# A change to a kernel

A Trainium2 kernel in raw Bass. Each change is traced through the code before it is run; then its result is given, and at the end why.

## The inputs

From the reference program:

~~~python
kernel_name = 'mk_sandwich_d1_jaxref_r4_061a62'
~~~

The reference program's inputs, by name, type and shape:

~~~text
L0_attn_hidden_states: float32 [2, 1024, 512]
L0_attn_w_qkv: float32 [512, 1536]
L0_attn_b_qkv: float32 [1536]
L0_attn_w_proj: float32 [512, 512]
L0_attn_b_proj: float32 [512]
L0_ffn_gate_w: float32 [8, 512]
L0_ffn_w1: float32 [8, 352, 512]
L0_ffn_w2: float32 [8, 512, 352]
L0_ffn_w3: float32 [8, 352, 512]
L0_ffn_sw1: float32 [352, 512]
L0_ffn_sw2: float32 [512, 352]
L0_ffn_sw3: float32 [352, 512]
L0_ffn_expert_bias: float32 [8]
~~~

## The kernel

This version passes the check below. Parts that the changes do not touch are left out, as marked.

~~~python
import math
from contextlib import ExitStack
import numpy as np
import concourse.bass as bass
from concourse import mybir
F32 = mybir.dt.float32
F32R = mybir.dt.float32r
BF16 = mybir.dt.bfloat16
U32 = mybir.dt.uint32
ALU = mybir.AluOpType
ACT = mybir.ActivationFunctionType
P = 128
B, S, D = 2, 1024, 512
HEADS, HD = 16, 32
GROUPS = HEADS // 4
STEPS = B * GROUPS
DC = D // P
CH = 512
HALVES = S // CH
CHUNKS = B * HALVES
TT = CH // P
QT = S // P
HID = 352
MT = 3
MROWS = [128, 128, HID - 256]
E = 8
EPS = 1e-5
MASKED = -1e30
QMID = 256
def slopes():
    start = 2.0 ** (-2.0 ** (-(math.log2(HEADS) - 3)))
    return np.array([start * start ** i for i in range(HEADS)], np.float32)
def constants():
    p = np.arange(P)[:, None].astype(np.float32)
    c = np.arange(S)[None, :].astype(np.float32) - (S - P)
    rel = np.where(c <= p, HD * (c - p), MASKED).astype(np.float32)
    pos_key = (P * (np.arange(8)[None, :] - 4) + p - QMID).astype(np.float32)
    pos_query = (-HD * (P * (np.arange(QT)[None, :] % 4) + p - QMID)).astype(np.float32)
    sel = np.zeros((E, E, P), np.float32)
    for e in range(E):
        sel[e, e, :] = 1.0
    k, q = np.arange(P)[:, None], np.arange(P)[None, :]
    return {
        "rel": rel,
        "pos": np.concatenate([pos_key, pos_query], 1),
        "slopes": np.broadcast_to(slopes().reshape(GROUPS, 1, 4), (GROUPS, P, 4)).copy(),
        "ident": np.eye(P, dtype=np.float32),
        "future": np.where(k > q, np.float32(MASKED), np.float32(0)),
        "sel": sel.reshape(E, E * P),
        "iota": np.broadcast_to(np.arange(E, dtype=np.float32), (P, E)).copy(),
    }
class Chain:
    def __init__(self, sem, per_turn):
        self.sem, self.per_turn, self.n, self.base = sem, per_turn, 0, 0
    def turn(self, index):
        assert self.n in (0, self.per_turn), self.n
        self.base, self.n = index * self.per_turn, 0
    def post(self, ins):
        ins.then_inc(self.sem, 1)
        self.n += 1
    @property
    def count(self):
        return self.base + self.n
    def link(self, eng, ins):
        self.post(ins)
        eng.wait_ge(self.sem, self.count)
SCORE_UNITS = [(pair, qc, j) for pair in range(2) for qc in range(2) for j in range(4 * qc + 4)]
MAX_UNITS = [(h, i) for h in range(4) for i in range(QT)]
NS, NM = len(SCORE_UNITS), len(MAX_UNITS)
MAX_BY = 20
def max_units_at(v):
    return range(NM * v // MAX_BY, NM * (v + 1) // MAX_BY) if v < MAX_BY else range(0)
def group_of(v):
    pair, qc, _ = SCORE_UNITS[v]
    return 2 * pair + qc
GROUP_END = {v: group_of(v) for v in range(NS) if v == NS - 1 or group_of(v + 1) != group_of(v)}
C_UNITS = [("gate",), ("scores",), ("spread", 0)] + [("hidden", -1, m) for m in range(MT)]
for _e in range(E):
    C_UNITS += ([("spread", _e + 1)] if _e + 1 < E else []) + [("hidden", _e, m) for m in range(MT)]
C_SLOT = {u: n % 2 for n, u in enumerate(C_UNITS)}
C_TURN = {u: sum(1 for w in C_UNITS[:n] if C_SLOT[w] == n % 2) for n, u in enumerate(C_UNITS)}
C_TURNS = [sum(1 for u in C_UNITS if C_SLOT[u] == s) for s in range(2)]
A_CHAIN = 3
C_CHAIN = 18
def build(nc, x_in, wqkv, bqk, bv, wp, bp, gate, w1, w3, w2, sw1, sw3, sw2, eb,
          rel, pos, slp_in, ident_in, future_in, sel_in, iota_in, out):
    ctx = ExitStack()
    with ctx:
        def sem(name):
            return ctx.enter_context(nc.semaphore(name))
        def place(stack, name, shape, dt):
            return stack.enter_context(nc.sbuf_tensor(name, shape, dt))
        qk_d = nc.dram_tensor("qk_split", (STEPS, 2, 2, P, S), F32, kind="Internal").ap()
        v_d = nc.dram_tensor("v_rows", (STEPS, S, P), F32, kind="Internal").ap()
        att_d = nc.dram_tensor("attended", (STEPS, P, S), F32, kind="Internal").ap()
        w13r = place(ctx, "w13r", [P, E, 2, DC, HID], BF16)
        w2r = place(ctx, "w2r", [P, E, MT, D], BF16)
        ident = place(ctx, "ident", [P, P], F32)
        identb = place(ctx, "identb", [P, P], BF16)
        future = place(ctx, "future", [P, P], BF16)
        with ExitStack() as a:
            wqkv_hi = place(a, "wqkv_hi", [P, DC, 3 * D], F32R)
            wqkv_lo = place(a, "wqkv_lo", [P, DC, 3 * D], F32R)
            wraw = place(a, "wraw", [P, 2, DC, D], F32)
            x_a = place(a, "x_a", [P, HALVES, TT, D], F32)
            xn_a = place(a, "xn_a", [P, TT, D], F32)
            xT_hi_a = place(a, "xT_hi_a", [P, DC, CH], F32R)
            xT_lo_a = place(a, "xT_lo_a", [P, DC, CH], F32R)
            qk_out = place(a, "qk_out", [P, 4, 2, CH], F32R)
            v_out = place(a, "v_out", [P, 4, D], F32)
            bqk_a = place(a, "bqk_a", [P, 8], F32)
            bv_a = place(a, "bv_a", [P, D], F32)
            st_a = place(a, "st_a", [P, TT, 6], F32)
            mv_a = place(a, "mv_a", [P, TT, 2], F32)
            var_a = place(a, "var_a", [P, TT], F32)
            std_a = place(a, "std_a", [P, TT], F32)
            rstd_a = place(a, "rstd_a", [P, TT], F32)
        with ExitStack() as a:
            q_st = [place(a, f"q_st{n}", [P, 4, S], F32R) for n in range(2)]
            k_st = [place(a, f"k_st{n}", [P, 4, S], F32R) for n in range(2)]
            v_st = [place(a, f"v_st{n}", [P, QT, 4, 2 * HD], F32) for n in range(2)]
            probs = place(a, "probs", [P, 3, 2, CH], F32)
            alibi = place(a, "alibi", [P, 2, S], F32)
            biased = place(a, "biased", [P, 2, S], F32)
            rel_b = place(a, "rel_b", [P, S], F32)
            pos_b = place(a, "pos_b", [P, 16], F32)
            slp = [place(a, f"slp{n}", [P, 4], F32) for n in range(2)]
            key_bias = [place(a, f"key_bias{n}", [P, 4, 8], F32) for n in range(2)]
            rowmax = place(a, "rowmax", [P, 4, QT], F32)
            shift = place(a, "shift", [P, 4, QT], F32)
            shift_hi = place(a, "shift_hi", [4 * QT, P], F32R)
            shift_lo = place(a, "shift_lo", [4 * QT, P], F32R)
            rsum = place(a, "rsum", [P, 2, CH], F32)
            att = [place(a, f"att{n}", [P, S], F32) for n in range(2)]
        with ExitStack() as a:
            wp_c = place(a, "wp_c", [P, DC, D], F32)
            s13_hi = place(a, "s13_hi", [P, 2, DC, HID], F32R)
            s13_lo = place(a, "s13_lo", [P, 2, DC, HID], F32R)
            s2_hi = place(a, "s2_hi", [P, MT, D], F32R)
            s2_lo = place(a, "s2_lo", [P, MT, D], F32R)
            att_c = place(a, "att_c", [P, DC, CH], F32)
            x_c = place(a, "x_c", [P, TT, D], F32)
            y_c = place(a, "y_c", [P, TT, D], F32)
            xT_hi = place(a, "xT_hi", [P, DC, CH], F32R)
            xT_lo = place(a, "xT_lo", [P, DC, CH], F32R)
            xT = place(a, "xT", [P, DC, CH], F32)
            xs = place(a, "xs", [P, 2, DC, CH], BF16)
            gr = place(a, "gr", [P, 2, MT, CH], BF16)
            g_c = place(a, "g_c", [P, MT, CH], F32)
# ... lines 150 to 171 left out
        ps = ctx.enter_context(nc.psum_tensor("ps", [P, 8, 512], F32))
# ... lines 173 to 193 left out
        b_tab = sem("b_tab")
        b_init = sem("b_init")
        b_rows_init = sem("b_rows_init")
        b_in = [[sem(f"b_in{n}{pair}") for pair in range(2)] for n in range(2)]
        b_alibi = sem("b_alibi")
        b_kbias = sem("b_kbias")
# ... lines 200 to 208 left out
        b_pv = sem("b_pv")
        b_rec = sem("b_rec")
        b_att = sem("b_att")
        att_stored = [sem(f"att_stored{n}") for n in range(2)]
        c_w = sem("c_w")
# ... lines 214 to 239 left out
        def wait_alone(eng, sem, value):
            eng.wait_ge(sem, value)
            eng.sem_inc(waited_alone, 1)
        @block.sync
        def _(sp):
            sp.dma_start(ident[:, :], ident_in).then_inc(consts_in, 16)
            wq = wqkv.rearrange("(d p) n -> p d n", p=P)
            def load_x(b, half):
                sp.dma_start(x_a[:, half, :, :],
                             x_in[b, half * CH:(half + 1) * CH, :].rearrange("(t p) n -> p t n", p=P)
                             ).then_inc(ax_in[half], 16)
# ... lines 251 to 259 left out
            with sp.Fori(0, B) as b:
                for half in range(HALVES):
# ... lines 262 to 264 left out
                    for g in range(12):
                        slot = g % 4
                        sp.wait_ge(a_ev, c * 12 + g + 1)
                        if g < 8:
                            sp.dma_start(
                                qk_d[b * GROUPS + g % 4, g // 4, :, :, half * CH:(half + 1) * CH]
                                .rearrange("l p n -> p l n"),
                                qk_out[:, slot, :, :].bitcast(F32)).then_inc(qk_stored[slot], 16)
                        else:
                            row = half * CH + slot * P
                            for hg in range(GROUPS):
                                sp.dma_start(v_d[b * GROUPS + hg, row:row + P, :],
                                             v_out[:, slot, hg * P:(hg + 1) * P]
                                             ).then_inc(v_stored[slot], 16)
            for half in range(HALVES):
                sp.wait_ge(ax_in[half], 16 * (B + 1))
            for s in range(4):
                sp.wait_ge(qk_stored[s], 16 * 2 * CHUNKS)
                sp.wait_ge(v_stored[s], 16 * GROUPS * CHUNKS)
            sp.dma_start(rel_b[:, :], rel).then_inc(b_tab, 16)
            sp.dma_start(pos_b[:, :], pos).then_inc(b_tab, 16)
            def load_pair(it, par, pair):
                if not (isinstance(it, int) and it < 2):
                    sp.wait_ge(b_pv, (it - 2) * NS + (pair + 1) * NS // 2)
                heads = slice(2 * pair, 2 * pair + 2)
                for t, dst, halves in ((0, q_st[par], (0, 1, 0)), (1, k_st[par], (0, 0, 1))):
                    for r, l in enumerate(halves):
                        sp.dma_start(dst[HD * r:HD * (r + 1), heads, :].bitcast(F32),
                                     qk_d[it, t, l, 64 * pair:64 * (pair + 1), :]
                                     .rearrange("(h d) n -> d h n", d=HD)).then_inc(b_in[par][pair], 16)
                for h in range(2 * pair, 2 * pair + 2):
                    sp.dma_start(v_st[par][:, :, h, 0:HD],
                                 v_d[it, :, h * HD:(h + 1) * HD].rearrange("(j p) d -> p j d", p=P)
                                 ).then_inc(b_in[par][pair], 16)
                if pair == 0:
                    sp.dma_start(slp[par][:, :], slp_in[it % GROUPS]).then_inc(b_in[par][0], 16)
            def store_rows(it, par):
                if isinstance(it, int) and it == 0:
                    sp.wait_ge(b_rows_init, 1)
                sp.wait_ge(b_shhi, it + 1)
                sp.dma_start(q_st[par][96:97, :, :].bitcast(F32).rearrange("p h (i n) -> p (h i) n", n=P),
                             shift_hi[:, :].bitcast(F32)).then_inc(b_rows, 16)
                sp.wait_ge(b_shlo, it + 1)
                sp.dma_start(q_st[par][97:98, :, :].bitcast(F32).rearrange("p h (i n) -> p (h i) n", n=P),
                             shift_lo[:, :].bitcast(F32)).then_inc(b_rows, 16)
            def store_att(it, par):
                sp.wait_ge(b_att, 4 * it + 4)
                sp.dma_start(att_d[it], att[par][:, :]).then_inc(att_stored[par], 16)
            def sp_step(it, par, more=True, maxima=True, scores=True):
                if more:
                    load_pair(it + 1, 1 - par, 0)
                if maxima:
                    store_rows(it, par)
                if scores:
                    store_att(it - 1, 1 - par)
                if more:
                    load_pair(it + 1, 1 - par, 1)
            sp.wait_ge(b_init, 1)
            load_pair(0, 0, 0)
            load_pair(0, 0, 1)
            sp_step(0, 0, scores=False)
            sp_step(1, 1)
            with sp.Fori(1, STEPS // 2 - 1) as n:
                sp_step(2 * n, 0)
                sp_step(2 * n + 1, 1)
            sp_step(STEPS - 2, 0)
            sp_step(STEPS - 1, 1, more=False)
            sp_step(STEPS, 0, more=False, maxima=False)
            for n in range(2):
                sp.wait_ge(att_stored[n], 16 * STEPS // 2)
            att_rows = att_d.rearrange("(b g) p n -> b p g n", b=B)
            def load_att(b, half):
                sp.dma_start(att_c[:, :, :], att_rows[b, :, :, half * CH:(half + 1) * CH]
                             ).then_inc(c_att, 16)
            def load_tokens(b, half):
                sp.dma_start(x_c[:, :, :],
                             x_in[b, half * CH:(half + 1) * CH, :].rearrange("(t p) n -> p t n", p=P)
                             ).then_inc(c_x, 16)
            sp.dma_start(wp_c[:, :, :], wp.rearrange("(d p) n -> p d n", p=P)).then_inc(c_w, 16)
            sp.dma_start(bp_c[:, :], bp).then_inc(c_w, 16)
            load_att(0, 0)
            load_tokens(0, 0)
            sp.dma_start(xT[:, :, 0:HID], sw1.rearrange("(d p) n -> p d n", p=P)).then_inc(c_sraw[0], 16)
            sp.dma_start(y_c[:, :, 0:HID], sw3.rearrange("(d p) n -> p d n", p=P)).then_inc(c_sraw[1], 16)
            sp.dma_start(g_c[:, :, :], sw2.rearrange("m p n -> p m n")).then_inc(c_sraw[2], 16)
            sp.dma_start(gate_c[:, :, :], gate).then_inc(c_w, 16)
            sp.dma_start(eb_c[:, :], eb).then_inc(c_w, 16)
            sp.dma_start(iota_c[:, :], iota_in).then_inc(c_w, 16)
            sp.dma_start(sel_c[:, :, :], sel_in).then_inc(c_w, 16)
            with sp.Fori(0, B) as b:
                for half in range(HALVES):
                    c = b * HALVES + half
                    after = (b, 1) if half == 0 else ((b + 1) % B, 0)
                    wait_alone(sp, c_proj, c + 1)
                    load_att(*after)
                    wait_alone(sp, c_out, c + 1)
                    sp.dma_start(out[b, half * CH:(half + 1) * CH, :].rearrange("(t p) n -> p t n", p=P),
                                 y_c[:, :, :]).then_inc(c_stored, 16)
                    load_tokens(*after)
            sp.wait_ge(c_stored, 16 * CHUNKS)
            sp.wait_ge(c_att, 16 * (CHUNKS + 1))
            sp.wait_ge(c_x, 16 * (CHUNKS + 1))
        @block.gpsimd
        def _(pool):
            pool.dma_start(future[:, :], future_in).then_inc(mask_in, 16)
            for e in range(E):
                pool.dma_start(w13r[:, e, 0, :, :], w1[e].rearrange("(d p) n -> p d n", p=P)
                               ).then_inc(routed_in, 16)
                pool.dma_start(w13r[:, e, 1, :, :], w3[e].rearrange("(d p) n -> p d n", p=P)
                               ).then_inc(routed_in, 16)
                pool.dma_start(w2r[:, e, :, :], w2[e].rearrange("m p n -> p m n")
                               ).then_inc(routed_in, 16)
            for s in range(4):
                pool.wait_ge(qk_stored[s], 16 * 2 * CHUNKS)
                pool.wait_ge(v_stored[s], 16 * GROUPS * CHUNKS)
            for n in range(2):
                last = pool.memset(v_st[n][:, :, :, :], 1.0)
            last.then_inc(b_init, 1)
            pool.wait_ge(b_tab, 32)
            def tables(it, par, n):
                pool.wait_ge(b_in[par][0], 9 * 16 * (n + 1))
                if not (isinstance(it, int) and it < 2):
                    wait_alone(pool, b_exp, 2 * NS * (it - 1))
                for h in range(4):
                    last = pool.tensor_scalar(key_bias[par][:, h, :], pos_b[:, 0:8],
                                              slp[par][:, h:h + 1], None, ALU.mult)
                last.then_inc(b_kbias, 1)
                for h in range(4):
                    if not (isinstance(it, int) and it == 0 and h < 2):
                        wait_alone(pool, b_max, (it * 4 + h - 1) * QT)
                    pool.tensor_scalar(alibi[:, h % 2, :], rel_b[:, :], slp[par][:, h:h + 1], None,
                                       ALU.mult).then_inc(b_alibi, 1)
            tables(0, 0, 0)
            pool.wait_ge(b_alibi, 4)
            for n in range(2):
                pool.memset(q_st[n][96:128, :, :].bitcast(F32), 0.0)
                last = pool.memset(k_st[n][96:128, :, :].bitcast(F32), 1.0)
            last.then_inc(b_rows_init, 1)
            pool.wait_ge(b_rows_init, 1)
            tables(1, 1, 0)
            with pool.Fori(1, STEPS // 2) as n:
                tables(2 * n, 0, n)
                tables(2 * n + 1, 1, n)
            pool.wait_ge(routed_in, 16 * 3 * E)
        @block.scalar
        def _(act):
            def split_w(third):
                act.wait_ge(wraw_in[third % 2], 16 * (third // 2 + 1))
                act.copy(wqkv_hi[:, :, third * D:(third + 1) * D], wraw[:, third % 2, :, :]
                         ).then_inc(w_hi_done, 1)
# ... lines 415 to 434 left out
            def exps(it, par, v):
                pair, qc, j = SCORE_UNITS[v]
                q0 = max(P * j, CH * qc)
                width = CH * (qc + 1) - q0
                if v == 0:
                    act.wait_ge(b_kbias, it + 1)
                for e in range(2):
                    act.wait_ge(b_st, (it * NS + v) * 2 + e + 1)
                    if e == 0 and not (v < 3 and isinstance(it, int) and it == 0):
                        act.wait_ge(b_pv, it * NS + (v - 2))
                    act.activation(probs[:, v % 3, e, 0:width], ps[:, 4 + e, 0:width], ACT.Exp,
                                   bias=key_bias[par][:, 2 * pair + e, j - 4 * qc + 4:j - 4 * qc + 5],
                                   scale=1.0 / HD).then_inc(b_exp, 1)
            def shift_rows(it):
                act.wait_ge(b_shT, it + 1)
                if not (isinstance(it, int) and it == 0):
                    act.wait_ge(b_rows, 32 * it)
                act.copy(shift_hi[:, :], ps[0:4 * QT, 0, 0:P]).then_inc(b_shhi, 1)
            def act_step(it, par, maxima=True, scores=True):
                for v in range(NS):
                    if scores:
                        exps(it - 1, 1 - par, v)
                    if v == MAX_BY + 1 and maxima:
                        shift_rows(it)
            act_step(0, 0, scores=False)
# ... lines 460 to 470 left out
            with act.Fori(0, B) as b:
                for half in range(HALVES):
# ... lines 473 to 481 left out
                    for n, u in enumerate(C_UNITS):
                        act.wait_ge(c_use, c * len(C_UNITS) + n + 1)
                        slot = C_SLOT[u]
                        bank = 4 + 2 * slot
                        if u[0] == "gate":
                            act.activation(sc_c[:, :, :],
                                           ps[:, bank, 0:TT * E].rearrange("p (t e) -> p t e", e=E),
                                           ACT.Sigmoid).then_inc(c_free[slot], 1)
                        elif u[0] == "scores":
                            act.copy(scT_c[:, :], ps[0:E, bank, :]).then_inc(c_free[slot], 1)
                        elif u[0] == "hidden":
                            _, e, m = u
# ... lines 494 to 496 left out
                            if prev is not None:
                                act.wait_ge(c_free[C_SLOT[prev]],
                                            c * C_TURNS[C_SLOT[prev]] + C_TURN[prev] + 1)
                            act.activation(silu[0:r, t % 2, :], ps[0:r, bank, :], ACT.Silu
                                           ).then_inc(c_silu, 1)
                        if u == ("hidden", 0, 0):
# ... lines 503 to 509 left out
        def _(dve):
# ... lines 511 to 513 left out
            def norm_a(c, b, half):
# ... lines 515 to 524 left out
                dve.wait_ge(a_std, c + 1)
                ca.link(dve, dve.reciprocal(rstd_a[:, :], std_a[:, :]))
                for t in range(TT):
                    last = dve.tensor_scalar(xn_a[:, t, :], x_a[:, half, t, :], mv_a[:, t, 0:1],
                                             rstd_a[:, t:t + 1], ALU.subtract, ALU.mult)
                last.then_inc(a_xn, 1)
            def split_w(third):
                dve.wait_ge(w_hi_done, third + 1)
                dve.tensor_tensor(wqkv_lo[:, :, third * D:(third + 1) * D], wraw[:, third % 2, :, :],
                                  wqkv_hi[:, :, third * D:(third + 1) * D], ALU.subtract
                                  ).then_inc(w_lo_done, 1)
# ... lines 536 to 540 left out
                    norm_a(c, b, half)
                    for d in range(DC):
                        dve.wait_ge(a_xhi, c * DC + d + 1)
                        dve.tensor_tensor(xT_lo_a[:, d, :], ps[:, d, :], xT_hi_a[:, d, :],
                                          ALU.subtract).then_inc(a_xlo, 1)
                    for g in range(12):
                        slot = g % 4
                        if g < 8:
                            dve.wait_ge(a_hi, c * 8 + g + 1)
                            dve.scalar_tensor_tensor(
                                out=qk_out[:, slot, 1, :], in0=ps[:, 4 + slot, :],
                                scalar=bqk_a[:, g:g + 1], in1=qk_out[:, slot, 0, :],
                                op0=ALU.add, op1=ALU.subtract).then_inc(a_ev, 1)
                        else:
                            dve.wait_ge(a_mm, c * 12 + g + 1)
                            if half:
                                dve.wait_ge(v_stored[slot], 16 * GROUPS * c)
                            dve.tensor_tensor(v_out[:, slot, :], ps[:, 4 + slot, :], bv_a[:, :],
                                              ALU.add).then_inc(a_ev, 1)
                for slot in range(4):
                    dve.wait_ge(v_stored[slot], 16 * GROUPS * HALVES * (b + 1))
            for s in range(4):
                dve.wait_ge(qk_stored[s], 16 * 2 * CHUNKS)
                dve.wait_ge(v_stored[s], 16 * GROUPS * CHUNKS)
            dve.wait_ge(b_tab, 32)
            def row_max(it, u):
                h, i = MAX_UNITS[u]
                width = P * (i + 1)
                if i == 0:
                    dve.wait_ge(b_alibi, it * 4 + h + 1)
                if u == 0 and not (isinstance(it, int) and it == 0):
                    dve.wait_ge(b_shift, it)
                if not (isinstance(it, int) and it == 0 and u < 2):
                    dve.wait_ge(b_max, it * NM + u - 1)
                wait_alone(dve, b_s1, it * NM + u + 1)
                bank = 2 * (u % 2)
                dve.tensor_tensor_reduce(
                    biased[:, u % 2, 0:width],
                    ps[:, bank:bank + 2, :].rearrange("p a b -> p (a b)")[:, 0:width],
                    alibi[:, h % 2, S - width:S], 1.0, -3e38, ALU.add, ALU.max,
                    rowmax[:, h, i:i + 1]).then_inc(b_max, 1)
            def shifts(it, par):
                dve.wait_ge(b_max, it * NM + NM)
                if not (isinstance(it, int) and it == 0):
                    dve.wait_ge(b_shT, it)
                for h in range(4):
                    last = dve.scalar_tensor_tensor(
                        out=shift[:, h, :], in0=pos_b[:, 8:16], scalar=slp[par][:, h:h + 1],
                        in1=rowmax[:, h, :], op0=ALU.mult, op1=ALU.subtract)
                last.then_inc(b_shift, 1)
            def shift_low(it):
                dve.wait_ge(b_shhi, it + 1)
                dve.tensor_tensor(shift_lo[:, :], ps[0:4 * QT, 0, 0:P], shift_hi[:, :], ALU.subtract
                                  ).then_inc(b_shlo, 1)
            def normalise(it, par, v, n):
                g = GROUP_END[v]
                pair, qc = divmod(g, 2)
                bank = 6 + g % 2
                dve.wait_ge(b_pv, it * NS + v + 1)
                if g == 2 and not (isinstance(it, int) and it == 0):
                    dve.wait_ge(att_stored[1 - par], 16 * (n + par))
                if not (isinstance(it, int) and it == 0 and g < 2):
                    dve.wait_ge(b_att, it * 4 + g - 1)
                dve.reciprocal(rsum[:, g % 2, :], ps[:, bank, :]).then_inc(b_rec, 1)
                dve.wait_ge(b_rec, it * 4 + g + 1)
                for e in range(2):
                    h = 2 * pair + e
                    last = dve.tensor_tensor(att[par][HD * h:HD * (h + 1), qc * CH:(qc + 1) * CH],
                                             ps[64 * e:64 * e + HD, bank, :],
                                             rsum[64 * e + HD:64 * e + 2 * HD, g % 2, :], ALU.mult)
                last.then_inc(b_att, 1)
            def dve_step(it, par, n, maxima=True, scores=True):
                for v in range(NS):
                    if maxima:
                        for u in max_units_at(v):
                            row_max(it, u)
                        if v == MAX_BY:
                            shifts(it, par)
                        if v == MAX_BY + 1:
                            shift_low(it)
                    if scores and v - 2 in GROUP_END:
                        normalise(it - 1, 1 - par, v - 2, n)
                if scores:
                    normalise(it - 1, 1 - par, NS - 1, n)
            dve_step(0, 0, 0, scores=False)
            dve_step(1, 1, 0)
            with dve.Fori(1, STEPS // 2) as n:
                dve_step(2 * n, 0, n - 1)
                dve_step(2 * n + 1, 1, n)
            dve_step(STEPS, 0, STEPS // 2 - 1, maxima=False)
            for n in range(2):
                dve.wait_ge(att_stored[n], 16 * STEPS // 2)
            dve.wait_ge(c_shi, 1)
            dve.tensor_tensor(s13_lo[:, 0, :, :], xT[:, :, 0:HID], s13_hi[:, 0, :, :],
                              ALU.subtract).then_inc(c_slo, 1)
            dve.wait_ge(c_shi, 2)
            dve.tensor_tensor(s13_lo[:, 1, :, :], y_c[:, :, 0:HID], s13_hi[:, 1, :, :],
                              ALU.subtract).then_inc(c_slo, 1)
            dve.wait_ge(c_shi, 3)
# ... lines 640 to 643 left out
            def stats(c, k, src):
                for t in range(TT):
                    last = dve.bn_stats(st_c[:, t, :], src(t))
                cc.post(last)
                wait_alone(dve, c_chain, cc.count)
                for t in range(TT):
                    last = dve.bn_aggr(mv_c[:, t, :], st_c[:, t, :])
                cc.link(dve, last)
                dve.tensor_scalar(var_c[:, :], mv_c[:, :, 1], EPS, None, ALU.add).then_inc(c_var, 1)
                dve.wait_ge(c_std, c * 3 + k + 1)
                cc.link(dve, dve.reciprocal(rstd_c[:, :], std_c[:, :]))
            def normed(t, dst, src):
                return dve.tensor_scalar(dst, src, mv_c[:, t, 0:1], rstd_c[:, t:t + 1],
                                         ALU.subtract, ALU.mult)
            with dve.Fori(0, B) as b:
                for half in range(HALVES):
# ... lines 660 to 703 left out
                    cc.link(dve, last)
                    dve.tensor_tensor(wsc_c[:, :, :], both_c[:, :, :], sc_c[:, :, :], ALU.mult
                                      ).then_inc(c_wsc, 1)
                    for n, u in enumerate(C_UNITS):
                        slot = C_SLOT[u]
                        bank = 4 + 2 * slot
                        if u[0] == "spread":
                            e = u[1]
# ... lines 712 to 715 left out
                            for d in range(DC):
                                last = dve.tensor_tensor(xs[:, e % 2, d, :], xT[:, d, :], ps[:, bank, :],
                                                         ALU.mult)
                            last.then_inc(c_free[slot], 1)
                        elif u[0] == "hidden":
# ... lines 721 to 726 left out
                            else:
                                dst = gr[0:r, e % 2, m, :]
                                if m == 0 and e >= 2:
                                    dve.wait_ge(c_down, c * (E + 1) + e)
                            dve.tensor_tensor(dst, silu[0:r, t % 2, :], ps[0:r, bank + 1, :],
                                              ALU.mult).then_inc(c_free[slot], 1)
                        if u == ("hidden", 0, 0):
                            for m in range(MT):
# ... lines 735 to 749 left out
        def _(pe):
            def split_product(dst, terms, start=True, stop=True):
                for n, (lhsT, rhs) in enumerate(terms):
                    last = pe.matmul(dst, lhsT, rhs, start=start and n == 0,
                                     stop=stop and n == len(terms) - 1)
                return last
            pe.wait_ge(consts_in, 48)
            with pe.Fori(0, B) as b:
                for half in range(HALVES):
# ... lines 759 to 766 left out
                    for g in range(12):
                        if g % 4 == 0 and half == 0:
                            pe.wait_ge(w_lo_done, g // 4 + 1)
                        if g >= 4:
# ... lines 771 to 786 left out
            def max_scores(it, u, par):
                h, i = MAX_UNITS[u]
                width = P * (i + 1)
                if u == 0 and not (isinstance(it, int) and it == 0):
                    pe.wait_ge(b_shlo, it)
                if not (u < 2 and isinstance(it, int) and it == 0):
                    pe.wait_ge(b_max, it * NM + (u - 1))
                for c in range(0, width, 512):
                    w = min(512, width - c)
                    last = pe.matmul(ps[:, 2 * (u % 2) + c // 512, 0:w],
                                     q_st[par][0:96, h, i * P:(i + 1) * P],
                                     k_st[par][0:96, h, c:c + w], start=True, stop=True)
                last.then_inc(b_s1, 1)
            def scores_of(it, v, par):
                pair, qc, j = SCORE_UNITS[v]
                q0 = max(P * j, CH * qc)
                width = CH * (qc + 1) - q0
                for e in range(2):
                    h = 2 * pair + e
                    if not (v == 0 and isinstance(it, int) and it == 0):
                        pe.wait_ge(b_exp, (it * NS + (v - 1)) * 2 + e + 1)
                    last = pe.matmul(ps[:, 4 + e, 0:width], k_st[par][:, h, j * P:(j + 1) * P],
                                     q_st[par][:, h, q0:q0 + width], start=True, stop=P * j != q0)
                    if P * j == q0:
                        last = pe.matmul(ps[:, 4 + e, 0:P], identb[:, :], future[:, :],
                                         start=False, stop=True)
                    last.then_inc(b_st, 1)
            def values_of(it, v, par):
                pair, qc, j = SCORE_UNITS[v]
                g = group_of(v)
                q0 = max(P * j, CH * qc)
                width = CH * (qc + 1) - q0
                if j == 0 and not (g < 2 and isinstance(it, int) and it == 0):
                    pe.wait_ge(b_att, it * 4 + (g - 1))
                for e in range(2):
                    pe.wait_ge(b_exp, (it * NS + v) * 2 + e + 1)
                    last = pe.matmul(ps[64 * e:64 * (e + 1), 6 + g % 2, q0 - CH * qc:CH],
                                     v_st[par][:, j, 2 * pair + e, :],
                                     probs[:, v % 3, e, 0:width],
                                     start=j == 0, stop=j == 4 * qc + 3)
                last.then_inc(b_pv, 1)
            def pe_step(it, par, n, maxima=True, scores=True):
                if scores:
                    pe.wait_ge(b_rows, 32 * it)
                for v in range(NS):
                    if scores:
                        scores_of(it - 1, v, 1 - par)
                    if maxima:
                        for u in max_units_at(v):
                            if u == 0:
                                pe.wait_ge(b_in[par][0], 9 * 16 * (n + 1))
                            if u == NM // 2:
                                pe.wait_ge(b_in[par][1], 8 * 16 * (n + 1))
                            max_scores(it, u, par)
                    if scores and v:
                        values_of(it - 1, v - 1, 1 - par)
                    if maxima and v == MAX_BY + 1:
                        pe.wait_ge(b_shift, it + 1)
                        pe.transpose(ps[0:4 * QT, 0, 0:P],
                                     shift[:, :, :].rearrange("p h i -> p (h i)"), ident[:, :]
                                     ).then_inc(b_shT, 1)
                if scores:
                    values_of(it - 1, NS - 1, 1 - par)
            pe_step(0, 0, 0, scores=False)
            pe_step(1, 1, 0)
            with pe.Fori(1, STEPS // 2) as n:
                pe_step(2 * n, 0, n)
                pe_step(2 * n + 1, 1, n)
            pe_step(STEPS, 0, None, maxima=False)
            pe.wait_ge(b_att, 4 * STEPS)
            pe.wait_ge(c_w, 96)
            def down(c, e):
                if e < 0:
                    pe.wait_ge(c_glo, (c + 1) * MT)
                else:
                    u = ("hidden", e, MT - 1)
                    pe.wait_ge(c_free[C_SLOT[u]], c * C_TURNS[C_SLOT[u]] + C_TURN[u] + 1)
                    u = ("hidden", e, MT - 2)
                    pe.wait_ge(c_free[C_SLOT[u]], c * C_TURNS[C_SLOT[u]] + C_TURN[u] + 1)
                for t in range(TT):
                    tok = slice(t * P, (t + 1) * P)
                    for m in range(MT):
                        r = MROWS[m]
# ... lines 870 to 875 left out
                        else:
                            last = pe.matmul(ps[:, t, :], gr[0:r, e % 2, m, tok], w2r[0:r, e, m, :],
                                             start=False, stop=e == E - 1 and m == MT - 1)
                last.then_inc(c_down, 1)
            with pe.Fori(0, B) as b:
                for half in range(HALVES):
# ... lines 882 to 894 left out
                    for n, u in enumerate(C_UNITS):
                        slot = C_SLOT[u]
                        bank = 4 + 2 * slot
                        if C_TURN[u]:
                            pe.wait_ge(c_free[slot], c * C_TURNS[slot] + C_TURN[u])
                        if u[0] == "gate":
                            pe.wait_ge(c_xT, (c + 1) * DC)
                            for t in range(TT):
                                for d in range(DC):
                                    last = pe.matmul(ps[:, bank, t * E:(t + 1) * E],
                                                     xT[:, d, t * P:(t + 1) * P], gate_c[:, d, :],
                                                     start=d == 0, stop=d == DC - 1)
                        elif u[0] == "scores":
                            pe.wait_ge(c_wsc, c + 1)
                            for t in range(TT):
                                last = pe.transpose(ps[0:E, bank, t * P:(t + 1) * P], wsc_c[:, t, :],
                                                    ident[:, :])
                        elif u[0] == "spread":
                            w = ("scores",)
                            pe.wait_ge(c_free[C_SLOT[w]], c * C_TURNS[C_SLOT[w]] + C_TURN[w] + 1)
                            last = pe.matmul(ps[:, bank, :], sel_c[:, u[1], :], scT_c[:, :],
                                             start=True, stop=True)
                        else:
# ... lines 918 to 927 left out
                            for k in range(2):
                                terms = []
                                for d in range(DC):
# ... lines 931 to 934 left out
                                    else:
                                        terms += [(w13r[:, e, k, d, m * P:m * P + r],
                                                   xs[:, e % 2, d, :])]
                                last = split_product(ps[0:r, bank + k, :], terms)
                        last.then_inc(c_use, 1)
                        if u[0] == "hidden" and u[1] >= 0 and u[2] == MT - 1:
                            down(c, u[1] - 1)
                    down(c, E - 1)
                    pe.wait_ge(c_y, c + 1)
C_UNITS_HIDDEN = [u for u in C_UNITS if u[0] == "hidden"]
def kernel(**inputs):
# ... lines 946 to 949 left out
    def columns(w):
        return np.ascontiguousarray(np.swapaxes(w, -1, -2))
    def rows_padded(w):
        w = columns(w)
        w = np.pad(w, [(0, 0)] * (w.ndim - 2) + [(0, pad), (0, 0)])
        return w.reshape(*w.shape[:-2], MT, P, D)
# ... lines 956 to 975 left out
    args = [nc.dram_tensor(f"in_{k}", v.shape, mybir.dt.from_np(v.dtype), kind="ExternalInput").ap()
            for k, v in arrays.items()]
    args.append(nc.dram_tensor("y", (B, S, D), F32, kind="ExternalOutput").ap())
# ... lines 979 to 982 left out
~~~

## The check

Each version is built for the chip and then run in the instruction-level simulator with its race detector on. The run must end, and the outputs must be finite and agree with the reference within bounds. A version can fail by a data race, a semaphore race, a deadlock, NaN or inf, wrong values, a read of memory that it has not written, or a refusal by the build. The simulator fills memory that was never written with NaN and refuses most reads of bytes that still belong to an earlier tile.

## Change 1, to the kernel above

~~~diff
--- before.py
+++ after.py
@@ -65,7 +65,7 @@
         self.post(ins)
         eng.wait_ge(self.sem, self.count)
 SCORE_UNITS = [(pair, qc, j) for pair in range(2) for qc in range(2) for j in range(4 * qc + 4)]
-MAX_UNITS = [(h, i) for h in range(4) for i in range(QT)]
+MAX_UNITS = [(h, i) for h in range(4) for k in range(QT // 2) for i in (QT - 1 - k, k)]
 NS, NM = len(SCORE_UNITS), len(MAX_UNITS)
 MAX_BY = 20
 def max_units_at(v):
@@ -118,7 +118,8 @@
         with ExitStack() as a:
             q_st = [place(a, f"q_st{n}", [P, 4, S], F32R) for n in range(2)]
             k_st = [place(a, f"k_st{n}", [P, 4, S], F32R) for n in range(2)]
-            v_st = [place(a, f"v_st{n}", [P, QT, 4, 2 * HD], F32) for n in range(2)]
+            v_st = [place(a, f"v_st{n}", [P, QT, P], F32) for n in range(2)]
+            ones = place(a, "ones", [P, HD], F32)
             probs = place(a, "probs", [P, 3, 2, CH], F32)
             alibi = place(a, "alibi", [P, 2, S], F32)
             biased = place(a, "biased", [P, 2, S], F32)
@@ -292,10 +293,9 @@
                         sp.dma_start(dst[HD * r:HD * (r + 1), heads, :].bitcast(F32),
                                      qk_d[it, t, l, 64 * pair:64 * (pair + 1), :]
                                      .rearrange("(h d) n -> d h n", d=HD)).then_inc(b_in[par][pair], 16)
-                for h in range(2 * pair, 2 * pair + 2):
-                    sp.dma_start(v_st[par][:, :, h, 0:HD],
-                                 v_d[it, :, h * HD:(h + 1) * HD].rearrange("(j p) d -> p j d", p=P)
-                                 ).then_inc(b_in[par][pair], 16)
+                cols = slice(64 * pair, 64 * (pair + 1))
+                sp.dma_start(v_st[par][:, :, cols], v_d[it, :, cols].rearrange("(j p) d -> p j d", p=P)
+                             ).then_inc(b_in[par][pair], 16)
                 if pair == 0:
                     sp.dma_start(slp[par][:, :], slp_in[it % GROUPS]).then_inc(b_in[par][0], 16)
             def store_rows(it, par):
@@ -319,7 +319,6 @@
                     store_att(it - 1, 1 - par)
                 if more:
                     load_pair(it + 1, 1 - par, 1)
-            sp.wait_ge(b_init, 1)
             load_pair(0, 0, 0)
             load_pair(0, 0, 1)
             sp_step(0, 0, scores=False)
@@ -377,12 +376,10 @@
             for s in range(4):
                 pool.wait_ge(qk_stored[s], 16 * 2 * CHUNKS)
                 pool.wait_ge(v_stored[s], 16 * GROUPS * CHUNKS)
-            for n in range(2):
-                last = pool.memset(v_st[n][:, :, :, :], 1.0)
-            last.then_inc(b_init, 1)
+            pool.memset(ones[:, :], 1.0).then_inc(b_init, 1)
             pool.wait_ge(b_tab, 32)
             def tables(it, par, n):
-                pool.wait_ge(b_in[par][0], 9 * 16 * (n + 1))
+                pool.wait_ge(b_in[par][0], 8 * 16 * (n + 1))
                 if not (isinstance(it, int) and it < 2):
                     wait_alone(pool, b_exp, 2 * NS * (it - 1))
                 for h in range(4):
@@ -601,14 +598,11 @@
                     dve.wait_ge(att_stored[1 - par], 16 * (n + par))
                 if not (isinstance(it, int) and it == 0 and g < 2):
                     dve.wait_ge(b_att, it * 4 + g - 1)
-                dve.reciprocal(rsum[:, g % 2, :], ps[:, bank, :]).then_inc(b_rec, 1)
+                dve.reciprocal(rsum[64:128, g % 2, :], ps[64:128, bank, :]).then_inc(b_rec, 1)
                 dve.wait_ge(b_rec, it * 4 + g + 1)
-                for e in range(2):
-                    h = 2 * pair + e
-                    last = dve.tensor_tensor(att[par][HD * h:HD * (h + 1), qc * CH:(qc + 1) * CH],
-                                             ps[64 * e:64 * e + HD, bank, :],
-                                             rsum[64 * e + HD:64 * e + 2 * HD, g % 2, :], ALU.mult)
-                last.then_inc(b_att, 1)
+                dve.tensor_tensor(att[par][64 * pair:64 * (pair + 1), qc * CH:(qc + 1) * CH],
+                                  ps[0:64, bank, :], rsum[64:128, g % 2, :], ALU.mult
+                                  ).then_inc(b_att, 1)
             def dve_step(it, par, n, maxima=True, scores=True):
                 for v in range(NS):
                     if maxima:
@@ -820,13 +814,17 @@
                     pe.wait_ge(b_att, it * 4 + (g - 1))
                 for e in range(2):
                     pe.wait_ge(b_exp, (it * NS + v) * 2 + e + 1)
-                    last = pe.matmul(ps[64 * e:64 * (e + 1), 6 + g % 2, q0 - CH * qc:CH],
-                                     v_st[par][:, j, 2 * pair + e, :],
-                                     probs[:, v % 3, e, 0:width],
-                                     start=j == 0, stop=j == 4 * qc + 3)
+                    h = 2 * pair + e
+                    for row, lhsT in ((HD * e, v_st[par][:, j, HD * h:HD * (h + 1)]),
+                                      (64 + HD * e, ones[:, :])):
+                        last = pe.matmul(ps[row:row + HD, 6 + g % 2, q0 - CH * qc:CH], lhsT,
+                                         probs[:, v % 3, e, 0:width], start=j == 0,
+                                         stop=j == 4 * qc + 3, tile_position=(0, row))
                 last.then_inc(b_pv, 1)
             def pe_step(it, par, n, maxima=True, scores=True):
                 if scores:
+                    if isinstance(it, int) and it == 1:
+                        pe.wait_ge(b_init, 1)
                     pe.wait_ge(b_rows, 32 * it)
                 for v in range(NS):
                     if scores:
@@ -834,9 +832,9 @@
                     if maxima:
                         for u in max_units_at(v):
                             if u == 0:
-                                pe.wait_ge(b_in[par][0], 9 * 16 * (n + 1))
+                                pe.wait_ge(b_in[par][0], 8 * 16 * (n + 1))
                             if u == NM // 2:
-                                pe.wait_ge(b_in[par][1], 8 * 16 * (n + 1))
+                                pe.wait_ge(b_in[par][1], 7 * 16 * (n + 1))
                             max_scores(it, u, par)
                     if scores and v:
                         values_of(it - 1, v - 1, 1 - par)
~~~

### Trace

1. The diff in order.
 - `MAX_UNITS`: within a head, `i` now runs 7,0,6,1,5,2,4,3. This touches `max_scores`, `row_max`, PSUM banks 0-3, `biased`, `alibi`, `rowmax`, `b_alibi`, `b_s1` and `b_max`.
 - `v_st` becomes `[P, QT, P]`. A new `ones` is `[P, HD]`.
 - `load_pair`: one v DMA per pair instead of two, on `b_in`.
 - SP: `sp.wait_ge(b_init, 1)` is removed.
 - Pool: the memsets of `v_st` are replaced by one of `ones`, on `b_init`. The threshold in `tables` goes from 9*16 to 8*16.
 - `normalise`: reciprocal of partitions 64:128, then one multiply of 64 partitions, on `rsum`, `att`, `b_rec` and `b_att`.
 - `values_of`: four 32-column matmuls with `tile_position=(0, row)`, banks 6 and 7.
 - `pe_step`: a `b_init` wait at `it == 1`, and thresholds 8*16 and 7*16.

2. Unit order on PE. `max_scores` uses bank `2 * (u % 2)`. At u=0, i=7 and width=1024, so two matmuls go to banks 0 and 1. At u=1, i=0 and width=128, in bank 2. At u=2, i=6 and width=896, in banks 0 and 1 after `b_max` >= 1. At u=31, i=3 and width=512, in bank 2. Every unit keeps its own slot pair, and reuse of a pair waits for the maximum of unit u-2. The split `u == NM // 2` = 16 is still the first unit of head 2, which belongs to pair 1. PSUM closes.

3. Unit order on DVE: which line orders the first read of `alibi` after its write? The writer is Pool: `pool.tensor_scalar(alibi[:, h % 2, :], rel_b[:, :], ...).then_inc(b_alibi, 1)`. The reader is `tensor_tensor_reduce` with `alibi[:, h % 2, S - width:S]`. The guard is
 `if i == 0: dve.wait_ge(b_alibi, it * 4 + h + 1)`.
 In the old order i=0 was the first unit of each head. Now u=8h has i=7, and i=0 comes at u=8h+1.
 Trip it=0, u=0: h=0, i=7, so no `b_alibi` wait. The `b_shift` wait is skipped because it=0, and the `b_max` wait is skipped because u<2. What is left is `wait_alone(dve, b_s1, 1)`. The read covers all 1024 columns of `alibi[:, 0]`.

4. Does `b_s1` bring the order indirectly? PE posts it after `pe.wait_ge(b_in[par][0], 8 * 16)` and two matmuls. At it=0 and u=0 PE waits on neither `b_alibi` nor `b_kbias`. SP posts `b_in` after its own loads and waits on nothing from `tables`. DVE's earlier `dve.wait_ge(b_tab, 32)` covers only the SP loads of `rel_b` and `pos_b`. No path leads from Pool's write to this read.
 The timing is not kind either. Pool starts from the same `b_in[0][0]` and must first do four `key_bias` operations before the 1024-column product. PE needs only two matmuls of 512 columns. The read can run before or during the write.

5. The other heads. Head 1, u=8, it=0: the last `b_alibi` value DVE waited for is 1, at u=1, while head 1 needs 2. Head 2, u=16: Pool rewrites `alibi[:, 0]` after `b_max` >= 8. DVE has only waited for `b_alibi` >= 2 at u=9, and 3 is needed. Middle trip it=4, u=0: the last wait was for 4*3+3+1 = 16, and 17 is needed. Last trip it=7, h=3, u=24: the last wait was 31, and 32 is needed. The first unit of every head reads a buffer whose write nothing orders before it. The reverse direction, write after read, holds: Pool's `wait_alone(pool, b_max, (it * 4 + h - 1) * QT)` covers all eight units of head h-2.

6. Would the early read meet never-written bytes instead? Taking the places as stacked in order, `q_st` 32 KiB, `k_st` 32, `v_st` 8, `ones` 128 B and `probs` 12 put `alibi` at about 84 to 92 KiB. In phase A that range holds `xn_a` (80-88) and `xT_hi_a` (88-96), after 24+24+16+16 KiB. Those bytes were written in phase A, so a fill of NaN is unlikely to be met. The fault is stale or half-written data through an unordered pair of accesses.

7. `v_st` and its counts. `load_pair` issues 3 q + 3 k + 1 v = 7 DMAs, plus `slp` for pair 0 = 8. Thresholds 8*16 and 7*16 match, for all of PE and Pool. The v destination is `[128, 8, 64]` and the source `v_d[it, :, cols]` rearranges to `[128, 8, 64]`. Head 3 reads columns 96:128, loaded by pair 1. Closed.

8. The removed SP wait. It ordered the Pool memset of `v_st` before the loads, and that memset is gone. SP itself waits on `qk_stored` and `v_stored` in full before phase B. The memsets of `q_st` and `k_st` rows 96:128 touch rows that `load_pair` does not write, and `store_rows` waits on `b_rows_init`. Closed.

9. `ones`. Written by Pool after the same full store waits; PE waits `b_init` >= 1 at it=1, before `values_of(0, ...)`. It is never rewritten in phase B. Space shrinks: two `v_st` lose 4 KiB each and `ones` adds 128 B.

10. `values_of`. Rows are 0 and 64 for e=0, and 32 and 96 for e=1. lhsT is `[128, 32]` and the output is 32 partitions at `row`, so column tile `(0, row)` agrees with the output's start partition, as the Trainium skill's TensorE page requires. Each output lies in its own quadrant of bank 6 or 7. The PSUM page says a starting matmul clears written bits per bank and quadrant, so the four groups do not clear each other. At j=0, q0 equals CH*qc when qc is 0 or 1, so all 512 columns are started. All four row tiles are the same full-height tile. `b_pv` sits on the last matmul, and the skill states that MATMULs complete in program order. Closed.

11. `normalise`. Rows 64:96 hold head 2*pair's sum, and 96:128 that of head 2*pair+1; rows 0:64 hold the values. The multiply pairs row 0 with 64 and 32 with 96. Output `64 * pair` equals the old `HD * h` range. in0 is PSUM and in1 is SBUF, so there is one PSUM input and one SBUF input. The `b_rec` wait stands between the reciprocal and its read. Closed.

12. Weighing. The matmul, DMA and normalisation changes hold. The reordering leaves `if i == 0` guarding the second unit of each head, so Pool's `alibi` write and DVE's read at u=8h are unordered on every head, from it=0, u=0. The race detector should report this before any output is compared; wrong values would be the second effect. The forecast is a data race on `alibi`.

Verdict before the run: it fails with a data race (chance of passing: 3 in 100).

### Result

The version read memory that it had not written, or went out of bounds.

~~~text
RuntimeError: Attempt to read data for sbuf tensor alibi (id: 35) accessed memory that's potentially conflicting with
  - xn_a (line 92, 
~~~

## Trying a fix

Step 3 found this fault: the unguarded first unit reads `alibi` before Pool has written it. Per step 6 those bytes still belong to `xn_a`, the tensor that the message names before it is cut. The wait must follow the unit number.

~~~diff
--- before.py
+++ after.py
@@ -564,5 +564,5 @@
                 h, i = MAX_UNITS[u]
                 width = P * (i + 1)
-                if i == 0:
+                if u % QT == 0:
                     dve.wait_ge(b_alibi, it * 4 + h + 1)
                 if u == 0 and not (isinstance(it, int) and it == 0):
~~~

Units 0, 8, 16 and 24 now wait for 4*it+h+1 before any read of that head, as in the passing version. Pool posts `b_alibi` without needing that read, so no cycle arises, and no count or space changes. The remaining risk is a fault that the stop hid in the 32-column matmuls at rows 32 and 96, the written-bits or the 64-partition multiply; their counts and ranges hold on recount. Chance of passing: 90 in 100.

The patched version passed the check.

The run confirms that the moved wait removes the refusal, and that the rest of the change passes the simulator's check with it; the patched version was not run on a chip. The patch cures the fault. It puts one wait per head before the first use of each `alibi` slot, as before the change, and keeps the new unit order and the `v_st`, `ones` and `normalise` parts. It gives up no part of the change, and no other printed place needs the same repair. The try named only `xn_a` as the owner of the bytes: by step 6's layout unit 0 reads from 84 KiB + 128 B to 88 KiB + 128 B, so the last 128 bytes lie in `xT_hi_a`.

## Why change 1 failed

The deciding rule comes from the stated check: most reads of bytes that still belong to an earlier tensor are refused, whatever values they hold. Before the change, i=0 opened every head, so `if i == 0` put the `b_alibi` wait ahead of every read of it. That it=0, u=0 is the failing read is likely; the message prints no instruction.

A chip could be harmed too. The Trainium skill's overview page says engines run in parallel and synchronize only through semaphores, so DVE could add stale phase A data or an earlier head's bias, giving wrong row maxima.

The trace in hindsight. Steps 3 to 5 found the missing order. Step 12 went wrong: it said the race detector "should report this before any output is compared" without setting that against the ownership check, which acts when the read executes. Step 6 asked the right question and computed the overlap, then dismissed it because those bytes "were written in phase A". It tested only the NaN fill. The stated check also refuses most reads of bytes that still belong to an earlier tensor, and `alibi` had no write of its own yet. Step 4 had already argued that the read can come first. Together these pointed to the refusal. The verdict that the version fails was right; the kind of failure was not.

Step 10's "All four row tiles are the same full-height tile" is loosely worded: there is one full-height row tile and four column tiles. The patched version passed with those matmuls unchanged.

To carry over. When a loop's visiting order changes, check that each wait guarded by a particular index value still runs before the first use. If the unguarded read can precede the buffer's first write and its bytes overlap an earlier phase's tensor, expect the ownership refusal.
